# Order in which the Scalar engine splits the first twenty adjacency pieces at the end of the layer-0 support loop

A Trainium2 kernel in raw Bass, reviewed for correctness before it was run.

## The reference

~~~python
import numpy as np
import jax
import jax.numpy as jnp
def _softmax(x, axis=-1):
    return jax.nn.softmax(x, axis=axis)
def _gelu(x):
    return jax.nn.gelu(x, approximate=True)
def _silu(x):
    return jax.nn.silu(x)
def _sigmoid(x):
    return jax.nn.sigmoid(x)
def _layernorm(x, axis=-1, eps=1e-05):
    m = jnp.mean(x, axis=axis, keepdims=True)
    v = jnp.var(x, axis=axis, keepdims=True)
    return (x - m) / jnp.sqrt(v + eps)
def _scatter_add(tgt, idx, src, axis=0):
    return tgt.at[idx].add(src)
def _segment_sum(src, seg, n):
    return jax.ops.segment_sum(src, seg, n)
kernel_name = 'mk_adj_preln_d2_adj_r2_83f32d'
def setup_inputs(seed: int=0):
    np.random.seed(seed)
    _w = jnp.asarray
    def _rec_inputs():
        import jax
        import jax.numpy as jnp
        _gk = jax.random.key(seed)
        x = 0.5 + 0.2887 * jax.random.normal(jax.random.fold_in(_gk, 1), (2048, 512), jnp.float32)
        _a = jax.random.bernoulli(jax.random.fold_in(_gk, 2), 0.000976562, (2048, 2048))
        _a = jnp.logical_or(_a, jnp.eye(2048, dtype=bool))
        _af = _a.astype(jnp.float32)
        _af = _af * jax.random.uniform(jax.random.fold_in(_gk, 3), (2048, 2048), jnp.float32, 0.05, 1)
        adj = _af
        return (x, adj)
    x, adj = _rec_inputs()
    def _L0_gnn_setup():
        import jax, jax.numpy as jnp
        import numpy as np
        NBITS = 4
        N_NODES = 4096
        IN_F = 512
        OUT_F = 512
        def _act_quant(x, alpha, b):
            n = float(2 ** b - 1)
            xd = x / alpha
            xc = jnp.minimum(xd, 1.0)
            xq = jnp.round(xc * n) / n
            return xq * alpha
        def _weight_quant(w, alpha, b):
            n = float(2 ** b - 1)
            wd = w / alpha
            wc = jnp.clip(wd, -1.0, 1.0)
            wq = jnp.round(jnp.abs(wc) * n) / n * jnp.sign(wc)
            return wq * alpha
        key = jax.random.key(seed)
        k1, k2, k3 = jax.random.split(key, 3)
        stdv = 1.0 / np.sqrt(OUT_F)
        inp = {'input': jax.random.uniform(k1, (N_NODES, IN_F), dtype=jnp.float32), 'adj': jax.random.uniform(k2, (N_NODES, N_NODES), dtype=jnp.float32), 'adj_scaling_factor': jnp.float32(2.0), 'weight': jax.random.uniform(k3, (IN_F, OUT_F), minval=-stdv, maxval=stdv, dtype=jnp.float32), 'wgt_alpha': jnp.float32(3.0), 'act_alpha': jnp.float32(1.0), 'act_alpha2': jnp.float32(1.0)}
        return inp
    _L0_gnn_all = _L0_gnn_setup()
    _L0_gnn_in = {k: v for k, v in _L0_gnn_all.items() if k in ('adj_scaling_factor', 'weight', 'wgt_alpha', 'act_alpha', 'act_alpha2')}
    del _L0_gnn_all
    def _L1_gnn_setup():
        import jax, jax.numpy as jnp
        import numpy as np
        N, H, E, HEADS = (1500, 512, 10000, 8)
        DK = H // HEADS
        key = jax.random.key(seed)
        k1, k2, k3, k4 = jax.random.split(key, 4)
        inst_feature = jax.random.normal(k1, (N, H), dtype=jnp.float32)
        rel_pair_index = jax.random.randint(k2, (E, 2), 0, N, dtype=jnp.int64)
        agg = jnp.zeros((N, N), dtype=jnp.float32)
        agg = agg.at[rel_pair_index[:, 0], rel_pair_index[:, 1]].set(1.0)
        agg = agg.at[jnp.arange(N), jnp.arange(N)].set(1.0)
        std = float(np.sqrt(2.0 / (H + DK)))
        Wq = jax.random.normal(k3, (H, H), dtype=jnp.float32) * std
        Wk = jax.random.normal(k4, (H, H), dtype=jnp.float32) * std
        bq = jnp.zeros((H,), dtype=jnp.float32)
        bk = jnp.zeros((H,), dtype=jnp.float32)
        return {'inst_feature': inst_feature, 'aggregator_matrix': agg, 'rel_pair_index': rel_pair_index, 'Wq': Wq, 'bq': bq, 'Wk': Wk, 'bk': bk}
    _L1_gnn_all = _L1_gnn_setup()
    _L1_gnn_in = {k: v for k, v in _L1_gnn_all.items() if k in ('rel_pair_index', 'Wq', 'bq', 'Wk', 'bk')}
    del _L1_gnn_all
    return {'x': x, 'adj': adj, 'L0_gnn_adj_scaling_factor': _L0_gnn_in['adj_scaling_factor'], 'L0_gnn_weight': _L0_gnn_in['weight'], 'L0_gnn_wgt_alpha': _L0_gnn_in['wgt_alpha'], 'L0_gnn_act_alpha': _L0_gnn_in['act_alpha'], 'L0_gnn_act_alpha2': _L0_gnn_in['act_alpha2'], 'L1_gnn_rel_pair_index': _L1_gnn_in['rel_pair_index'], 'L1_gnn_Wq': _L1_gnn_in['Wq'], 'L1_gnn_bq': _L1_gnn_in['bq'], 'L1_gnn_Wk': _L1_gnn_in['Wk'], 'L1_gnn_bk': _L1_gnn_in['bk']}
def reference(x, adj, L0_gnn_adj_scaling_factor, L0_gnn_weight, L0_gnn_wgt_alpha, L0_gnn_act_alpha, L0_gnn_act_alpha2, L1_gnn_rel_pair_index, L1_gnn_Wq, L1_gnn_bq, L1_gnn_Wk, L1_gnn_bk):
    import jax
    import jax.numpy as jnp
    def _L0_gnn_ref(input, adj, adj_scaling_factor, weight, wgt_alpha, act_alpha, act_alpha2):
        import jax, jax.numpy as jnp
        import numpy as np
        NBITS = 4
        N_NODES = 4096
        IN_F = 512
        OUT_F = 512
        def _act_quant(x, alpha, b):
            n = float(2 ** b - 1)
            xd = x / alpha
            xc = jnp.minimum(xd, 1.0)
            xq = jnp.round(xc * n) / n
            return xq * alpha
        def _weight_quant(w, alpha, b):
            n = float(2 ** b - 1)
            wd = w / alpha
            wc = jnp.clip(wd, -1.0, 1.0)
            wq = jnp.round(jnp.abs(wc) * n) / n * jnp.sign(wc)
            return wq * alpha
        bit = NBITS
        wb = bit - 1
        mean = jax.lax.stop_gradient(jnp.mean(weight))
        std = jax.lax.stop_gradient(jnp.std(weight, ddof=1))
        w_norm = (weight - mean) / std
        weight_q = _weight_quant(w_norm, wgt_alpha, wb)
        x = _act_quant(input, act_alpha, bit)
        wgt_delta = wgt_alpha / (2 ** (bit - 1) - 1)
        act_delta = act_alpha / (2 ** bit - 1)
        support = jnp.matmul(x / act_delta, weight_q / wgt_delta)
        support = support * act_delta * wgt_delta
        support = jax.nn.relu(support)
        support_q = _act_quant(support, act_alpha2, bit)
        support_delta = act_alpha2 / (2 ** bit - 1)
        output = jnp.matmul(adj / adj_scaling_factor, support_q / support_delta)
        return output * adj_scaling_factor * support_delta
    def _L1_gnn_ref(inst_feature, aggregator_matrix, rel_pair_index, Wq, bq, Wk, bk):
        import jax, jax.numpy as jnp
        import numpy as np
        N, H, E, HEADS = (1500, 512, 10000, 8)
        DK = H // HEADS
        n = inst_feature.shape[0]
        sub = rel_pair_index[:, 0]
        obj = rel_pair_index[:, 1]
        q = (inst_feature[sub] @ Wq.T + bq).reshape(-1, HEADS, DK)
        k = (inst_feature[obj] @ Wk.T + bk).reshape(-1, HEADS, DK)
        att = ((q * k).sum(-1) / np.sqrt(DK)).T.astype(inst_feature.dtype)
        scores = jnp.zeros((HEADS, n, n), dtype=inst_feature.dtype)
        scores = scores.at[:, sub, obj].set(att)
        mask = (1.0 - aggregator_matrix).astype(bool)
        scores = jnp.where(mask[None], -jnp.inf, scores)
        di = jnp.arange(n)
        scores = scores.at[:, di, di].set(1e-07)
        attn = jax.nn.softmax(scores, axis=2)
        aggregator_factor = attn.sum(axis=0) / HEADS
        return aggregator_factor @ inst_feature
    h = jnp.maximum(_layernorm(x, axis=-1), 0.0)
    x = x + _L0_gnn_ref(h, adj, L0_gnn_adj_scaling_factor, L0_gnn_weight, L0_gnn_wgt_alpha, L0_gnn_act_alpha, L0_gnn_act_alpha2)
    h = jnp.maximum(_layernorm(x, axis=-1), 0.0)
    x = x + _L1_gnn_ref(h, adj, L1_gnn_rel_pair_index, L1_gnn_Wq, L1_gnn_bq, L1_gnn_Wk, L1_gnn_bk)
    return x
_drawn_inputs = setup_inputs
def setup_inputs(seed=0):
    import zlib
    import numpy as np
    out = dict(_drawn_inputs(seed))
    spreads = {'L1_gnn_bq': (0.0, 0.1), 'L1_gnn_bk': (0.0, 0.1)}
    factors = {}
    for name, (base, spread) in spreads.items():
        noise = np.random.default_rng([zlib.crc32(name.encode()), seed]).standard_normal(out[name].shape)
        drawn = base * np.exp(spread * noise) if base else spread * noise
        out[name] = jnp.asarray(drawn.astype(out[name].dtype))
    for name, factor in factors.items():
        out[name] = (out[name] * factor).astype(out[name].dtype)
    return out
~~~

## The kernel before

This version failed with a data race:

~~~text
RaceCondition: Single-core race (core 0)
READ(hi) without proper synchronization with prior op WRITE(hi) which is Activation instruction #79, but this READ is only synchronized with Activation instructions through #78.
Prior Instruction I-386 : ACT Activation out=[dt.float32r@hi_set+1536:[[6144, 128], [1, 512]]] in=[dt.float32@raw_set+7680:[[14336, 128], [1, 512]], 0, 1, 0] func=ActivationFunctionType.Copy  update:S[hi_piece]++1
Current Instruction I-1477 : DVE TensorTensor wait:S[hi_piece]>=16 out=[dt.float32r@lo_set+1536:[[6144, 128], [1, 512]]] in=[dt.float32@raw_set+7680:[[14336, 128], [1, 512]], dt.float32@hi_set+1536:[[6144, 128], [1, 512]]] op=AluOpType.subtract  update:S[lo_piece]++1
~~~

Parts that the change does not touch are left out, as marked.

~~~python
from contextlib import ExitStack
import concourse.bass as bass
from concourse import mybir
ALU = mybir.AluOpType
ACT = mybir.ActivationFunctionType
AX_X = mybir.AxisListType.X
F32 = mybir.dt.float32
F32R = mybir.dt.float32r
BF16 = mybir.dt.bfloat16
U8 = mybir.dt.uint8
I16 = mybir.dt.int16
I32 = mybir.dt.int32
P = 128
EPS = 1e-5
ACT_LEVELS = 15.0
WGT_LEVELS = 7.0
BELOW_ONE = 1.0 - 2.0**-24
S_SCALE, S_WA, S_AA, S_AA2 = range(4)
C_RSC, C_RWA, C_RAA, C_RAA2, C_QIN, C_SUP0, C_SUP, C_OUT0, C_OUT, C_W = range(10)
W_MEAN, W_D, W_SQ, W_VAR, W_INV, W_ROOT, W_SCALE, W_BIAS = range(8)
def gnn_kernel(nc, x, adj, adj_t, weight, scalars, pairs, wq_t, bq, wk_t, bk, is_pair, out):
    N, D = x.shape
    T = N // P
    KD = D // P
    GT = 4
    G = T // GT
    CHUNK = T * P
    PIECE = CHUNK // 4
    NE = pairs.shape[0]
    EP = next(p for p in range(P, 0, -1) if NE % p == 0)
    EC = NE // EP
    HEADS = 8
    DK = D // HEADS
    LAG = 2
    WARM_SUMS, WARM_FIRST, WARM_T, WARM_S = 14, 14, (12, 4), (0, 12)
    RAW = 7
    PARTS = 3
    RING = 4
    ctx = ExitStack()
    with ctx:
        def sb(name, shape, dt):
            return ctx.enter_context(nc.sbuf_tensor(name, shape, dt))
        def ps(name, shape, dt):
            return ctx.enter_context(nc.psum_tensor(name, shape, dt))
# ... lines 45 to 48 left out
        def sem(name):
            return ctx.enter_context(nc.semaphore(name))
# ... lines 51 to 111 left out
        FIRST = len(first_ln)
# ... lines 113 to 156 left out
        out_stored = [sem(f"out_stored{b}") for b in range(RING)]
        row_counted = sem("row_counted")
        flag_sum = sem("flag_sum")
        flag_ready = sem("flag_ready")
        first_stored = sem("first_stored")
        g_chain = sem("g_chain")
        g_h2_scaled = sem("g_h2_scaled")
        g_h2 = sem("g_h2")
        g_zeroed = sem("g_zeroed")
        g_iota = sem("g_iota")
        g_pairs_zero = sem("g_pairs_zero")
        g_pairs_in = sem("g_pairs_in")
        g_pair_at = sem("g_pair_at")
        g_scattered = sem("g_scattered")
        g_weights_in = sem("g_weights_in")
        g_h_staged = sem("g_h_staged")
        g_hT_in_psum = sem("g_hT_in_psum")
        g_hT_ready = sem("g_hT_ready")
        g_projected = sem("g_projected")
        g_qk_ready = sem("g_qk_ready")
        g_rows_in = sem("g_rows_in")
        g_q_staged = sem("g_q_staged")
        g_scores = sem("g_scores")
        g_scores_read = sem("g_scores_read")
        g_max_ready = sem("g_max_ready")
        g_exp_ready = sem("g_exp_ready")
        g_attn_ready = sem("g_attn_ready")
        g_attnT_in_psum = sem("g_attnT_in_psum")
        g_attnT_ready = sem("g_attnT_ready")
        g_out_in_psum = sem("g_out_in_psum")
        g_out_ready = sem("g_out_ready")
        g_out_stored = sem("g_out_stored")
        def ws(i):
            return w_sm[:, i:i + 1]
        def wait_hi(eng, k):
            if k <= GT:
                eng.wait_ge(hi_piece, 4 * (k + 1))
            else:
                eng.wait_ge(hi_ready, k - GT)
        def wait_lo(eng, k):
            if k <= GT:
                eng.wait_ge(lo_piece, 4 * (k + 1))
            else:
                eng.wait_ge(lo_ready, k - GT)
        def wait_part_free(eng, k):
            if PARTS <= k < PARTS + GT - 1:
                eng.wait_ge(chunk_used, k - PARTS + 1)
            elif k >= PARTS:
                eng.wait_ge(acc_done, k - PARTS + 1)
        halves = [slice(0, D // 2), slice(D // 2, D)]
        last_halves = [(acc[(T - 1) % 8], halves[0]), (acc[(T - 3) % 8], halves[1])]
        def first_no(t):
            return next(n + 1 for n, (a, m) in enumerate(first_ln) if a <= t < a + m)
        def second_no(t):
            return FIRST + next(n + 1 for n, (a, m) in enumerate(second_ln) if a <= t < a + m)
        block = ctx.enter_context(nc.Block())
        def general(eng):
            eng.wait_ge(flag_ready, 1)
            return eng.If(eng.value_load(flag[0:1, 0:1]) > 0)
        def one_ahead(eng, *sems):
            for s, step in sems:
                eng.sem_inc(s, step)
        @block.sync
        def _(sp):
            def load_x(n):
                a, m = x_loads[n]
                sp.dma_start(x_sb[:, a:a + m, :],
                             x[a * P:(a + m) * P, :].rearrange("(t p) d -> p t d", p=P)).then_inc(x_in[n], 16)
            def load_w(k):
                sp.dma_start(w_sb[:, k, :], weight[k * P:(k + 1) * P, :]).then_inc(w_in[k], 16)
            def load_adj(k):
                if k >= RAW:
                    wait_lo(sp, k - RAW)
                    sp.wait_ge(screened, k - RAW + 1)
                sp.dma_start(raw[:, k % RAW, :], adj_t[k]).then_inc(adj_in[k % RAW], 16)
            def store(t):
                for n, cols in enumerate([slice(0, D)] if t < T - 1 else halves):
                    if t < T - 1:
                        sp.wait_ge(out_ready, t + 1)
                    else:
                        sp.wait_ge(last_out_ready, n + 1)
                    sp.dma_start(out[t * P:(t + 1) * P, cols], ring[:, t % RING, cols]).then_inc(out_stored[t % RING], 16)
            load_x(0)
            for k in range(KD):
                load_w(k)
            load_x(1)
            load_x(2)
            load_adj(0)
            load_x(3)
            load_adj(1)
            load_x(4)
            load_adj(2)
            load_x(5)
            for k in range(3, RAW):
                load_adj(k)
            nxt = RAW
            for s in range(GT, T):
                upto = min(T, RAW + 2 * (s - GT + 1))
                while nxt < upto:
                    load_adj(nxt)
                    nxt += 1
                for t in (range(GT) if s == GT else [s - 1]):
                    store(t)
            sp.wait_ge(flag_ready, 1)
            found = sp.value_load(flag[0:1, 0:1])
            store(T - 1)
            for b in range(RING):
                sp.wait_ge(out_stored[b], 16 * (T // RING + (b == (T - 1) % RING)))
            with sp.If(found > 0):
                one_ahead(sp, (g_out_stored, 16))
                sp.sem_inc(first_stored, 1)
                sp.dma_start(wqT_sb[:, :, :], wq_t.rearrange("(k p) o -> p k o", p=P)).then_inc(g_weights_in, 16)
                sp.dma_start(wkT_sb[:, :, :], wk_t.rearrange("(k p) o -> p k o", p=P)).then_inc(g_weights_in, 16)
                sp.dma_start(bias_q[:, :], bq).then_inc(g_weights_in, 16)
                sp.dma_start(bias_k[:, :], bk).then_inc(g_weights_in, 16)
                sp.dma_start(pair_sb[0:EP, :, :], pairs.rearrange("(p c) s -> p c s", p=EP)).then_inc(g_pairs_in, 16)
                sp.wait_ge(g_zeroed, 1)
                with sp.Fori(0, T) as t:
                    sp.dma_start(is_pair[bass.ds(t * P, P), :], raw[:, 0, :]).then_inc(g_pairs_zero, 16)
                sp.wait_ge(g_scattered, 16 * EC)
                with sp.Fori(0, T) as t:
                    sp.wait_ge(g_attn_ready, t + 1)
                    sp.dma_start(raw[:, 0, :], is_pair[bass.ds(t * P, P), :]).then_inc(g_rows_in, 16)
                    sp.dma_start(raw[:, 1, :], adj[bass.ds(t * P, P), :]).then_inc(g_rows_in, 16)
                    sp.wait_ge(g_out_ready, t + 2)
                    sp.dma_start(out[bass.ds(t * P, P), :], out_stage).then_inc(g_out_stored, 16)
                sp.wait_ge(g_out_stored, 16 * T + 16)
        @block.scalar
        def _(act):
            def split_piece(p):
                k, q = p // 4, p % 4
                if q == 0:
                    act.wait_ge(adj_in[k % RAW], 16 * (k // RAW + 1))
                    wait_part_free(act, k)
                cols = slice(q * PIECE, (q + 1) * PIECE)
                nc.scalar.activation(hi[:, k % PARTS, cols], raw[:, k % RAW, cols], ACT.Copy).then_inc(hi_piece, 1)
            def split_hi(k):
                act.wait_ge(adj_in[k % RAW], 16 * (k // RAW + 1))
                wait_part_free(act, k)
                nc.scalar.activation(hi[:, k % PARTS, :], raw[:, k % RAW, :], ACT.Copy).then_inc(hi_ready, 1)
            def root(n, a, m):
                act.wait_ge(inverse_ready, n)
                nc.scalar.activation(rs[:, a:a + m], rv[:, a:a + m], ACT.Sqrt).then_inc(root_ready, 1)
            def screen_ones(k):
                act.wait_ge(adj_in[k % RAW], 16 * (k // RAW + 1))
                nc.scalar.activation(junk[:, :], raw[:, k % RAW, :], ACT.Relu, bias=below[:, :],
                                     accum_out=screen[:, k:k + 1]).then_inc(screened, 1)
            def relu1(j):
                act.wait_ge(nm_ready, first_no(j))
                if j >= RING:
                    act.wait_ge(hq_ready, j - RING + 1)
                nc.scalar.activation(ring[:, j % RING, :], x_sb[:, j, :], ACT.Relu,
                                     bias=nm[:, j:j + 1]).then_inc(relu_ready, 1)
            def copy_T(j):
                act.wait_ge(hqT_in_psum, j + 1)
                if j >= 2:
                    act.wait_ge(sup_in_psum, j - 1)
                nc.scalar.activation(h_qT[:, j % 2, :], psT_i[j % 2], ACT.Copy).then_inc(hqT_ready, 1)
            def relu_sup(j):
                act.wait_ge(sup_in_psum, j + 1)
                if j >= 2:
                    act.wait_ge(sup_ready, j - 1)
                nc.scalar.activation(z_sup[:, j % 2, :], ps_S[j % 2][:, :], ACT.Relu,
                                     scale=cn[:, C_SUP:C_SUP + 1]).then_inc(z_ready, 1)
            def relu2(t):
                act.wait_ge(nm_ready, second_no(t))
                if t >= RING:
                    act.wait_ge(out_stored[t % RING], 16 * (t // RING))
                nc.scalar.activation(ring[:, t % RING, :], x_sb[:, t, :], ACT.Relu,
                                     bias=nm[:, t:t + 1]).then_inc(yp_ready, 1)
            def round_w(k):
                nc.scalar.activation(w_i[:, k, :], w_sb[:, k, :], ACT.Identity, bias=ws(W_BIAS),
                                     scale=ws(W_SCALE)).then_inc(w_rounded, 1)
            act.dma_start(sc[:, :], scalars.partition_broadcast(P)).then_inc(sc_in, 16)
            act.wait_ge(x_in[0], 16)
            nc.scalar.activation(junk[:, 0:D], x_sb[:, 0, :], ACT.Copy, accum_out=x0s[:, 0:1]).then_inc(x0_summed, 1)
            act.wait_ge(nm_ready, 1)
            nc.scalar.activation(junk[:, 0:D], x_sb[:, 0, :], ACT.Square, bias=nm[:, 0:1],
                                 accum_out=x0s[:, 1:2]).then_inc(x0_squared, 1)
            relu1(0)
            root(1, *first_ln[0])
            act.wait_ge(w_var, 1)
            W = D * D
            nc.scalar.activation(ws(W_ROOT), ws(W_INV), ACT.Sqrt, scale=-(W - 1.0) / W).then_inc(w_sd, 1)
            root(2, *first_ln[1])
            relu1(1)
            act.wait_ge(w_bias, 1)
            round_w(2)
            for j in range(T + LAG):
                if j < T:
                    copy_T(j)
                if j == 0:
                    round_w(3)
                if j % 2 == 0 and j + 2 < T:
                    n = first_no(j + 2)
                    root(n, *first_ln[n - 1])
                if j + 2 < T:
                    relu1(j + 2)
                if 1 <= j <= T:
                    relu_sup(j - 1)
                if j < T:
                    split_piece(j)
                if T - 2 <= j < T:
                    split_piece(j + 2)
                if j == T:
                    split_piece(T + 2)
                    split_piece(T + 3)
                if j == T + 1:
                    split_hi(GT + 1)
            act.wait_ge(const_ready, 3)
            seen = 0
            for s in range(GT, T):
                a, m = second_ln[s - GT]
                if s + 2 < T:
                    split_hi(s + 2)
                upto = min(s + 3, T, 2 * (s - GT + 1))
                if seen < upto:
                    screen_ones(seen)
                    seen += 1
                root(FIRST + 1 + s - GT, a, m)
                for t in range(a, a + m):
                    relu2(t)
                while seen < upto:
                    screen_ones(seen)
                    seen += 1
            assert seen == T
            root(FIRST + len(second_ln), T - 1, 1)
            with general(act):
                one_ahead(act, (g_qk_ready, 1))
                act.wait_ge(first_stored, 1)
                act.wait_ge(g_weights_in, 64)
                with act.Fori(0, T) as t:
                    act.wait_ge(g_projected, t + 2)
                    for o in range(KD):
                        nc.scalar.activation(qT[:, o, bass.ds(t * P, P)], acc[1][:, o * P:(o + 1) * P], ACT.Identity,
                                             bias=bias_q[:, o:o + 1])
                        ins = nc.scalar.activation(kT[:, o, bass.ds(t * P, P)], acc[2][:, o * P:(o + 1) * P],
                                                   ACT.Identity, bias=bias_k[:, o:o + 1])
                    ins.then_inc(g_qk_ready, 1)
                with act.Fori(0, T) as t:
                    for h in range(HEADS):
                        act.wait_ge(g_max_ready, t * HEADS + (h + 1))
                        nc.scalar.activation(raw[:, 2, :], raw[:, 2, :], ACT.Exp, bias=soft[:, 1:2],
                                             accum_out=soft[:, 2:3]).then_inc(g_exp_ready, 1)
                    act.wait_ge(g_attnT_in_psum, t + 2)
                    act.wait_ge(g_out_in_psum, t + 1)
                    for b in range(KD):
                        ins = nc.scalar.activation(attn_T[:, b * D:(b + 1) * D], acc[b][:, :], ACT.Copy)
                    ins.then_inc(g_attnT_ready, 1)
        @block.gpsimd
        def _(pool):
            nc.gpsimd.memset(ident[:, :], 0.0).then_inc(ident_zero, 1)
            nc.gpsimd.memset(ones[:, :], 1.0).then_inc(const_ready, 1)
            pool.wait_ge(ident_zero, 1)
            nc.gpsimd.affine_select(out=ident[:, :], in_=ident[:, :], compare_op=ALU.not_equal, fill=1.0,
                                    base=0, pattern=[[-1, P]], channel_multiplier=1).then_inc(const_ready, 1)
            nc.gpsimd.memset(below[:, :], -BELOW_ONE).then_inc(const_ready, 1)
            done = [0]
            def chain(ins):
                done[0] += 1
                ins.then_inc(pool_chain, 1)
                pool.wait_ge(pool_chain, done[0])
            def negated_mean(n, a, m):
                pool.wait_ge(var_ready, n - 1)
                nc.gpsimd.tensor_scalar(nm[:, a:a + m], mv[:, a:a + m, 0], -1.0, None, ALU.mult).then_inc(nm_ready, 1)
            def refine(n, a, m, layer):
                r, v, q = rs[:, a:a + m], ve[:, a:a + m], nt[:, a:a + m]
                pool.wait_ge(root_ready, n)
                chain(nc.gpsimd.tensor_tensor(q, r, r, ALU.mult))
                chain(nc.gpsimd.tensor_tensor(q, q, v, ALU.mult))
                chain(nc.gpsimd.tensor_scalar(q, q, -0.5, 1.5, ALU.mult, ALU.add))
                ins = nc.gpsimd.tensor_tensor(r, r, q, ALU.mult)
                if layer == 0:
                    chain(ins)
                    pool.wait_ge(consts_ready, 1)
                    ins = nc.gpsimd.tensor_scalar(r, r, cn[:, C_QIN:C_QIN + 1], None, ALU.mult)
                ins.then_inc(r_ready, 1)
            pool.wait_ge(x0_summed, 1)
            nc.gpsimd.tensor_scalar(nm[:, 0:1], x0s[:, 0:1], -1.0 / D, None, ALU.mult).then_inc(nm_ready, 1)
            pool.wait_ge(x0_squared, 1)
            nc.gpsimd.tensor_scalar(ve[:, 0:1], x0s[:, 1:2], 1.0 / D, EPS, ALU.mult, ALU.add).then_inc(x0_var, 1)
            refine(1, *first_ln[0], 0)
            for n in range(2, FIRST + 1):
                negated_mean(n, *first_ln[n - 1])
                refine(n, *first_ln[n - 1], 0)
            for s in range(GT, T):
                n = FIRST + 1 + s - GT
                negated_mean(n, *second_ln[s - GT])
                refine(n, *second_ln[s - GT], 1)
            with general(pool):
                pool.wait_ge(first_stored, 1)
                nc.gpsimd.memset(raw[:, 0, :], 0.0).then_inc(g_zeroed, 1)
                nc.gpsimd.iota(iota[:, :], pattern=[[1, N]], base=0, channel_multiplier=0,
                               allow_small_or_imprecise_dtypes=True).then_inc(g_iota, 1)
                nc.gpsimd.memset(ident32[:, :], 0.0).then_inc(g_iota, 1)
                nc.gpsimd.iota(row_id[:, :], pattern=[[0, 1]], base=-P, channel_multiplier=1,
                               allow_small_or_imprecise_dtypes=True).then_inc(g_iota, 1)
                pool.wait_ge(g_iota, 3)
                nc.gpsimd.affine_select(out=ident32[:, :], in_=ident32[:, :], compare_op=ALU.not_equal, fill=1.0,
                                        base=0, pattern=[[-1, P]], channel_multiplier=1).then_inc(g_iota, 1)
                pool.wait_ge(g_pairs_zero, 16 * T)
                pool.wait_ge(g_pair_at, 1)
                table = is_pair.rearrange("n (m a) -> (n m) a", a=1)
                for c in range(EC):
                    if c:
                        pool.wait_ge(g_scattered, 16 * c)
                    nc.gpsimd.indirect_dma_start(
                        table, bass.IndirectOffsetOnAxis(ap=pair_at[0:EP, c:c + 1], axis=0), ones[0:EP, 0:1], None,
                    ).then_inc(g_scattered, 16)
        STEPS = 8 + 4 * HEADS - 1
        MASKED = 3e38
        DIAGONAL = 1e-7
        def general_vector(dve):
            one_ahead(dve, (g_hT_ready, 1), (g_attn_ready, 1), (g_out_ready, 1))
            dve.wait_ge(first_stored, 1)
            for t in range(T):
                nc.vector.tensor_scalar(h2[:, t, :], x_sb[:, t, :], mv[:, t, 0:1], rs[:, t:t + 1], ALU.subtract,
                                        ALU.mult).then_inc(g_h2_scaled, 1)
            for t in range(T):
                dve.wait_ge(g_h2_scaled, t + 1)
                nc.vector.tensor_scalar(h2[:, t, :], h2[:, t, :], 0.0, None, ALU.max).then_inc(g_h2, 1)
            dve.wait_ge(g_h2, T)
            dve.wait_ge(g_pairs_in, 16)
            nc.vector.scalar_tensor_tensor(pair_at[0:EP, :], pair_sb[0:EP, :, 0], float(N), pair_sb[0:EP, :, 1],
                                           ALU.mult, ALU.add).then_inc(g_pair_at, 1)
            dve.wait_ge(g_scattered, 16 * EC)
            with dve.Fori(0, T) as t:
                dve.wait_ge(g_projected, t + 1)
                nc.vector.tensor_copy(h_stage, h2[:, t, :]).then_inc(g_h_staged, 1)
                dve.wait_ge(g_hT_in_psum, t + 1)
                nc.vector.tensor_copy(hT_stage, acc[0][:, :]).then_inc(g_hT_ready, 1)
            dve.wait_ge(g_qk_ready, T + 1)
            dve.wait_ge(g_iota, 4)
            with dve.Fori(0, T) as t:
                done = [0]
                def chain(ins):
                    done[0] += 1
                    ins.then_inc(g_chain, 1)
                    dve.wait_ge(g_chain, t * STEPS + done[0])
                dve.wait_ge(g_scores, t * HEADS + 1)
                nc.vector.tensor_copy(q_stage.rearrange("p (k i) -> p k i", k=KD),
                                      qT[:, :, bass.ds(t * P, P)]).then_inc(g_q_staged, 1)
                chain(nc.vector.tensor_scalar(row_id[:, :], row_id[:, :], float(P), None, ALU.add))
                chain(nc.vector.tensor_scalar(on_diag[:, :], iota[:, :], row_id[:, 0:1], None, ALU.is_equal))
                dve.wait_ge(g_rows_in, t * 32 + 32)
                chain(nc.vector.tensor_scalar(raw[:, 1, :], raw[:, 1, :], 1.0, None, ALU.is_equal))
                dve.wait_ge(g_attnT_in_psum, t + 1)
                chain(nc.vector.tensor_tensor(attn, raw[:, 1, :], on_diag[:, :], ALU.max))
                chain(nc.vector.tensor_tensor(raw[:, 1, :], attn, on_diag[:, :], ALU.subtract))
                chain(nc.vector.tensor_tensor(raw[:, 0, :], raw[:, 0, :], raw[:, 1, :], ALU.mult))
                chain(nc.vector.tensor_scalar(raw[:, 1, :], attn, -1.0, MASKED, ALU.add, ALU.mult))
                chain(nc.vector.scalar_tensor_tensor(raw[:, 1, :], on_diag[:, :], DIAGONAL, raw[:, 1, :], ALU.mult, ALU.add))
                for h in range(HEADS):
                    dve.wait_ge(g_scores, t * HEADS + (h + 2))
                    for b in range(KD):
                        ins = nc.vector.scalar_tensor_tensor(raw[:, 2, b * D:(b + 1) * D], acc[4 * (h % 2) + b][:, :],
                                                             DK**-0.5, raw[:, 0, b * D:(b + 1) * D], ALU.mult, ALU.mult)
                    ins.then_inc(g_scores_read, 1)
                    dve.wait_ge(g_scores_read, t * HEADS + (h + 1))
                    chain(nc.vector.tensor_tensor(raw[:, 2, :], raw[:, 2, :], raw[:, 1, :], ALU.add))
                    chain(nc.vector.reduce_max(soft[:, 0:1], raw[:, 2, :], AX_X))
                    nc.vector.tensor_scalar(soft[:, 1:2], soft[:, 0:1], -1.0, None, ALU.mult).then_inc(g_max_ready, 1)
                    dve.wait_ge(g_exp_ready, t * HEADS + (h + 1))
                    chain(nc.vector.reciprocal(soft[:, 3:4], soft[:, 2:3]))
                    if h == 0:
                        ins = nc.vector.tensor_scalar(attn, raw[:, 2, :], soft[:, 3:4], None, ALU.mult)
                    else:
                        ins = nc.vector.scalar_tensor_tensor(attn, raw[:, 2, :], soft[:, 3:4], attn, ALU.mult, ALU.add)
                    if h < HEADS - 1:
                        chain(ins)
                ins.then_inc(g_attn_ready, 1)
                dve.wait_ge(g_out_in_psum, t + 2)
                dve.wait_ge(g_out_stored, t * 16 + 16)
                nc.vector.scalar_tensor_tensor(out_stage, acc[4][:, :], 1.0 / HEADS, x_sb[:, t, :],
                                               ALU.mult, ALU.add).then_inc(g_out_ready, 1)
                assert done[0] == STEPS
        @block.vector
        def _(dve):
            done = [0]
            def step(ins):
                done[0] += 1
                ins.then_inc(dve_chain, 1)
                return done[0]
            def chain(ins):
                dve.wait_ge(dve_chain, step(ins))
            def cc(i):
                return cn[:, i:i + 1]
            def scs(i):
                return sc[:, i:i + 1]
            def constants():
                dve.wait_ge(sc_in, 16)
                chain(nc.vector.reciprocal(cn[:, C_RSC:C_RAA2 + 1], sc[:, :]))
                nc.vector.tensor_scalar(cc(C_QIN), cc(C_RAA), ACT_LEVELS, None, ALU.mult)
                nc.vector.tensor_scalar(cc(C_W), cc(C_RWA), WGT_LEVELS, None, ALU.mult)
                nc.vector.scalar_tensor_tensor(cc(C_SUP0), scs(S_AA), 1.0 / WGT_LEVELS, scs(S_WA), ALU.mult, ALU.mult)
                chain(nc.vector.tensor_tensor(cc(C_OUT0), cc(C_RSC), scs(S_SCALE), ALU.mult))
                nc.vector.tensor_tensor(cc(C_SUP), cc(C_SUP0), cc(C_RAA2), ALU.mult)
                nc.vector.scalar_tensor_tensor(cc(C_OUT), cc(C_OUT0), 1.0 / ACT_LEVELS, scs(S_AA2), ALU.mult,
                                               ALU.mult).then_inc(consts_ready, 1)
            def wait_x(t):
                for n, (a, m) in enumerate(x_loads):
                    if a == t:
                        dve.wait_ge(x_in[n], 16)
            def stats(t):
                return nc.vector.bn_stats(st[:, t, :], x_sb[:, t, :])
            def mean_var(after, a, m):
                dve.wait_ge(dve_chain, after)
# ... lines 564 to 643 left out
            W = D * D
# ... lines 645 to 849 left out
def kernel(x, adj, L0_gnn_adj_scaling_factor, L0_gnn_weight, L0_gnn_wgt_alpha, L0_gnn_act_alpha, L0_gnn_act_alpha2,
# ... lines 851 to 855 left out
    N, D = x.shape
    T, GT = N // P, 4
# ... lines 858 to 874 left out
    args = [nc.dram_tensor(n, a.shape, mybir.dt.from_np(a.dtype), kind="ExternalInput").ap() for n, a in arrays.items()]
    out = nc.dram_tensor("out", x.shape, F32, kind="ExternalOutput").ap()
    is_pair = nc.dram_tensor("is_pair", (N, N), F32, kind="Internal").ap()
# ... lines 878 to 881 left out
~~~

## The change

The Scalar engine writes the high part of the first five adjacency chunks in 512-column pieces, and consumers count those pieces through `hi_piece`. The change makes the engine emit pieces 0 to 19 in strictly ascending order: one per trip up to trip 13, then two per trip for trips 14, 15 and 16. The n-th increment of `hi_piece` then always stands for piece n-1. The pieces of chunk 4 are still spread over the tail of the loop, so no burst of copies is left after it.

~~~diff
--- before.py
+++ after.py
@@ -353,15 +353,13 @@
                 if j + 2 < T:
                     relu1(j + 2)
                 if 1 <= j <= T:
                     relu_sup(j - 1)
-                if j < T:
+                if j < T - 2:
                     split_piece(j)
-                if T - 2 <= j < T:
-                    split_piece(j + 2)
-                if j == T:
-                    split_piece(T + 2)
-                    split_piece(T + 3)
+                elif j <= T:
+                    split_piece(2 * j - T + 2)
+                    split_piece(2 * j - T + 3)
                 if j == T + 1:
                     split_hi(GT + 1)
             act.wait_ge(const_ready, 3)
             seen = 0
~~~

## The check

The check is the build for the chip, then a run in the instruction-level simulator with its race detector on. The run must end, and the outputs must be finite and agree with the reference within bounds. The ways it can end:

A. it passes
B. a data race: two accesses to the same memory (SBUF, PSUM or DRAM) that nothing orders, a PSUM bank conflict among them
C. a semaphore race: a wait that different increments can meet, or an increment or clear that is not ordered with a wait and can change what the wait sees
D. deadlock or hang: instructions wait on each other for ever, whether the build finds the cycle, the simulator stops, or the run times out
E. NaN or inf turns up in an output or on the way
F. wrong values: finite, but they differ from the reference by more than the check allows
G. a read of memory that was never written or still holds another tile's data, or an access out of bounds
H. the build refuses the kernel: no space, an operand or instruction that the hardware rules do not allow, or a check of the builder such as low-precision accumulation
I. the chip stops the program with an error

## The review, before the run

**Sizes.** N = 2048 and D = 512 give T = 16, CHUNK = 2048 and PIECE = 512. With GT = 4, chunks 0 to 4 go by piece, which makes 20 pieces. Chunk 5 onward goes through `split_hi`.

**Piece order, trip by trip.** The old loop emitted 0..13, then 14 and 16 at j=14, 15 and 17 at j=15, and 18 and 19 at j=16. The sixteenth increment therefore belonged to piece 16. The Vector engine's read of piece 15 (raw slot 3, column 1536) waits `hi_piece>=16`, which is the reported race.

In the new loop `j < T - 2` covers 0..13. Then `2 * j - T + 2` and `+ 3` give 14,15 at j=14, 16,17 at j=15 and 18,19 at j=16. At j=17 `elif j <= T` is false and only `split_hi(GT + 1)` runs. All twenty pieces appear once and in order.

**Counts against waits.** `wait_hi` and `wait_lo` ask for 4, 8, 12, 16 and 20. After each trip `hi_piece` holds the same value as before: 16 after j=14, 18 after j=15, 20 after j=16. A consumer that waits by count is therefore released on the same trip as before, so no new cycle arises from `hi_piece`.

**Waits inside `split_piece`.** Only q == 0 waits.
- Piece 12 is untouched. It waits for `adj_in[3]` and `chunk_used >= 1`.
- Piece 15 moves one trip earlier and needs no wait of its own. Piece 12, earlier in the same queue, waited for the same slot and part.
- Piece 16 waits for `adj_in[4]` and `chunk_used >= 2`. It moves from j=14 to j=15, so that wait is only later and blocks less. Pieces 17 to 19 follow it, as they must.
- `split_hi(5)` still comes last and waits for `chunk_used >= 3`.

**Reuse of `hi` and `lo`.** Chunk 3 goes to part 0 and chunk 4 to part 1. The overwrite of part 1 starts with piece 16, behind `chunk_used >= 2`. A Vector write of low piece 16 that waits `hi_piece >= 17` inherits that order. In the old order, too, piece 16 preceded 17, so nothing is lost here.

**Vector engine order.** Its loop is not shown, and this is the least trusted place. If it handled piece 16 before 15, `lo_piece` would carry the same fault toward the PE and toward the reload of raw slot 3 (`wait_lo(sp, 3)` asks for 16).

The race report speaks against that. The read of piece 15 was synchronised only through Activation #78, the sixteenth increment. Had the Vector engine already waited for 17 on behalf of piece 16, it would have been synchronised through #79. So it takes 15 before 16, and its order agrees with the new Scalar order.

**Rest of the Scalar queue.** At j=14 the queue still runs `copy_T`, `relu_sup(13)` and two 512-column copies, as before. `relu1(j + 2)` stops at j=13, so the extra copy delays none of its calls. `copy_T(15)` and `relu_sup(14)` come after the j=14 pieces in both versions.

**Raw ring.** `load_adj(7)` to `load_adj(11)` wait for `lo_piece` 4 to 20 and for `screened` 1 to 5. The screens come after the loop and are unchanged. The first reload of a slot follows both of its readers.

**Shapes and numerics.** Slices are `q * PIECE` within part `k % PARTS` and slot `k % RAW`. The highest piece, 19, is k=4, q=3, columns 1536 to 2047, which is in bounds. Every element gets the same copy as before, so values do not change.

**What remains.** The previous run stopped at this race, so the later part of that version was not shown clean. A second fault in the hidden PE or Vector code is possible, but nothing visible suggests one.

Chances: A 0.87, B 0.05, C 0.01, D 0.03, E 0.005, F 0.02, G 0.005, H 0.005, I 0.005.

Forecast: A

## The result

The version failed with a data race.

~~~text
RaceCondition: Single-core race (core 0)
WRITE(junk) without proper synchronization with prior op WRITE(junk) which is Activation instruction #86, but this WRITE is only synchronized with Activation instructions through #84.
Prior Instruction I-401 : ACT Activation wait:S[adj_in0]>=16 out=[dt.uint8@junk_set:[[2048, 128], [1, 2048]], dt.float32@screen_set:[[16, 128], [1, 1]]] in=[dt.float32@raw_set:[[14336, 128], [1, 2048]], dt.float32@below_set:[[1, 128], [1, 1]], 1, 0] func=ActivationFunctionType.Relu  update:S[screened]++1
Current Instruction I-413 : ACT Activation wait:S[adj_in1]>=16 out=[dt.uint8@junk_set:[[2048, 128], [1, 2048]], dt.float32@screen_set+1:[[16, 128], [1, 1]]] in=[dt.float32@raw_set+2048:[[14336, 128], [1, 2048]], dt.float32@below_set:[[1, 128], [1, 1]], 1, 0] func=ActivationFunctionType.Relu  update:S[screened]++1
~~~

## The repair

A later version passed the same check. Against the failing version:

~~~diff
--- before.py
+++ after.py
@@ -293,18 +293,20 @@
             def split_hi(k):
                 act.wait_ge(adj_in[k % RAW], 16 * (k // RAW + 1))
                 wait_part_free(act, k)
                 nc.scalar.activation(hi[:, k % PARTS, :], raw[:, k % RAW, :], ACT.Copy).then_inc(hi_ready, 1)
             def root(n, a, m):
                 act.wait_ge(inverse_ready, n)
                 nc.scalar.activation(rs[:, a:a + m], rv[:, a:a + m], ACT.Sqrt).then_inc(root_ready, 1)
             def screen_ones(k):
                 act.wait_ge(adj_in[k % RAW], 16 * (k // RAW + 1))
+                if k:
+                    act.wait_ge(screened, k)
                 nc.scalar.activation(junk[:, :], raw[:, k % RAW, :], ACT.Relu, bias=below[:, :],
                                      accum_out=screen[:, k:k + 1]).then_inc(screened, 1)
             def relu1(j):
                 act.wait_ge(nm_ready, first_no(j))
                 if j >= RING:
                     act.wait_ge(hq_ready, j - RING + 1)
                 nc.scalar.activation(ring[:, j % RING, :], x_sb[:, j, :], ACT.Relu,
                                      bias=nm[:, j:j + 1]).then_inc(relu_ready, 1)
             def copy_T(j):
~~~

## Why

**The fault.** `screen_ones` writes its elementwise result into one scratch buffer on every call: `nc.scalar.activation(junk[:, :], raw[:, k % RAW, :], ACT.Relu, ...)`. All calls cover the same 128 x 2048 bytes of `junk`. The only wait inside the function is on `adj_in[k % RAW]`, which says that the input has landed. It says nothing about the previous write of `junk`.

The message shows the pair. The earlier instruction reads `raw_set` at 0 and writes `screen` column 0, so k=0. The later one reads `raw_set+2048` and writes `screen_set+1`, so k=1.

**Order of events.** On the first trip, s=4, `upto` is min(7, 16, 2) = 2. The Scalar queue holds `split_hi(6)`, `screen_ones(0)`, `root`, the `relu2` calls of that group, then `screen_ones(1)`.

The numbers can be counted out. In the first report piece 15 is #79. In the old trip j=15 the queue is `copy_T(15)`, `relu_sup(14)`, piece 15, piece 17, so #77 to #80. Trip j=16 gives #81 to #83, and j=17 gives `split_hi(5)` as #84. The change keeps the number of activations in each trip, so #85 is `split_hi(6)` and #86 is `screen_ones(0)`, as the new message says.

When `screen_ones(1)` starts, the waits passed since #86 are `inverse_ready` in `root`, `nm_ready` in `relu2`, and `adj_in[1] >= 16`. The reported bound of #84 shows that none of them covers an activation later than `split_hi(5)`. The one semaphore that #86 itself increments is `screened`. In the printed lines only `load_adj` waits on that semaphore, for chunks 7 and later. The Scalar queue never does. Issue order on the Scalar engine does not count as completion of an activation for the detector, so it reports two unordered writes.

**Relation to the change.** The diff does not touch `screen_ones`. The missing order was already in the earlier version, whose run stopped first at `hi_piece`. The new piece order was itself sound: the later version keeps those lines and passes.

**The repair.** `if k: act.wait_ge(screened, k)` is the whole difference. In the printed lines only `screen_ones` increments `screened`, once per call and in ascending k. A count of k therefore means that calls 0 to k-1 have completed, their writes of `junk` included. The wait is for instructions already ahead in the same queue, so it adds no cycle. `if k` skips the first call, which would otherwise wait for zero.

The two lines establish a real completion order between successive calls of `screen_ones`; they do not hide the buffer from the detector. Since they cover every k, they also cover later neighbours such as 1 and 2. The report names only the pair 0 and 1, and whether each later pair would have been reported is not run.

**Not settled.** The path by which the Scalar queue was synchronised through #84 runs through lines left out above. A separate scratch buffer per call, or alternating buffers, might also satisfy the detector; not run.

## On a chip

Probably only the checker objects: in the printed code nothing reads `junk`, and the useful result goes to a separate column, `screen[:, k:k + 1]`, so the order of two discarded writes changes no output. This rests on the code, which has lines left out; the Trainium skill's VectorE page does measure stale same-engine reads on trn2 without a semaphore, so a missing wait could matter if `junk` were ever read, but no run above tests this pair of writes on silicon.

## The review in hindsight

The review went wrong after "The screens come after the loop and are unchanged." That sentence is true, but unchanged was taken as already clean, although the review itself noted that the previous run had stopped at the first race. It placed the remaining risk in "the hidden PE or Vector code" and added "nothing visible suggests one". The fault was in printed Scalar code.

The review checked `hi`, `lo` and the raw ring but never listed `junk`. Asking who writes it in the printed lines gives two opening activations and sixteen `screen_ones` calls. The opening pair is ordered by `act.wait_ge(nm_ready, 1)`, behind the Pool engine's `pool.wait_ge(x0_summed, 1)`. A search of the printed lines for waits on `screened` finds only `sp.wait_ge(screened, k - RAW + 1)`. So nothing in the printed lines ordered one screen after the one before.

The analysis of the piece order was right, and the repaired run supports it. One count in it was wrong: "Activation #78, the sixteenth increment". With piece 15 at #79, the old sixteenth increment is piece 16 at #76, and #78 is `relu_sup(14)`. The inference about the Vector order survives, since the seventeenth increment is #79.

## What to carry to other kernels

When a run stopped at its first race, code that would have been reported later has not been cleared, even if the next change leaves it alone. Check scratch outputs too: list every writer of a throwaway SBUF buffer and find the wait or explicit drain that puts each write after completion of the one before, on the same engine as well. A semaphore that the writer increments orders the writer's own next instruction only if that queue waits on it, directly or through another engine.
